# A change to a kernel

A Trainium2 kernel in raw Bass. Each change is traced through the code before it is run; then its result is given, and at the end why.

## The inputs

The reference program's inputs, by name, type and shape:

~~~text
x: float32 [4, 512, 256]
ctx_1024: float32 [4, 512, 256]
mask_Bx1xSxS2_ik1: int32 [4, 1, 512, 512]
L0_xattn_adj: float32 [512, 512]
L0_xattn_Wq: float32 [256, 256]
L0_xattn_bq: float32 [256]
L0_xattn_Wk: float32 [256, 256]
L0_xattn_bk: float32 [256]
L0_xattn_Wv: float32 [256, 256]
L0_xattn_bv: float32 [256]
L0_xattn_Wo: float32 [256, 256]
L0_xattn_bo: float32 [256]
L0_ffn_gate_w: float32 [16, 256]
L0_ffn_Wg: float32 [16, 1024, 256]
L0_ffn_Wu: float32 [16, 1024, 256]
L0_ffn_Wd: float32 [16, 256, 1024]
L0_ffn_Sg: float32 [512, 256]
L0_ffn_Su: float32 [512, 256]
L0_ffn_Sd: float32 [256, 512]
~~~

## The kernel

This version passes the check below. Parts that the changes do not touch are left out, as marked.

~~~python
from contextlib import ExitStack
import concourse.bass as bass
from concourse import mybir
ALU = mybir.AluOpType
ACT = mybir.ActivationFunctionType
F32 = mybir.dt.float32
F32R = mybir.dt.float32r
BF16 = mybir.dt.bfloat16
I32 = mybir.dt.int32
U32 = mybir.dt.uint32
AX = mybir.AxisListType
P = 128
EPS = 1e-5
MASKED = 1e30
LARGEST = 3e38
Q_PART = [0, 0, 0, 1, 1, 2]
K_PART = [0, 1, 2, 0, 1, 0]
PAIR_RUNS = [(0, 3), (3, 5), (5, 6)]
STORES = (len(Q_PART), 3)
BATCH_STEPS = 64
QK_RING = 3
SP_RING = 13
PT_RING = 22
LAG = 7
PV_AT, PV_EVERY = 5, 4
BY_VECTOR = (1, 3, 6, 8, 12, 14)
WARM = {"start": 15, "norm": 12, "softmax": 0}
BY_TENSOR = 2
START = [(-15, "k", 0, "dve", 3), (-13, "xT", 0, "act", 4), (-13, "xT", 1, "act", 5), (-11, "q", 0, "dve", 6),
         (-10, "sk", 0, "act", 3), (-9, "sk", 1, "act", 4), (-8, "q", 1, "dve", 0), (-7, "sq", 0, "act", 5),
         (-6, "sq", 1, "act", 6)]
START_LATER = [(2, "k", 1, "dve"), (5, "v", 0, "dve"), (8, "v", 1, "dve"), (11, "v", 2, "dve"), (14, "v", 3, "dve")]
PROJECTIONS = [6, 8, 12, 15, 39, 42, 55, 57, 60, 63]
FIRST_PROJECTIONS = [17, 19, 22, 26]
DIVISION = 4
OUTPUTS = [22, 24, 26, 28, 31, 33, 45, 47, 49]
LAST_OUTPUTS = [21, 22, 23, 24, 25, 26, 31, 32, 34]
class Job:
    def __init__(self, step, kind, b, i, engine, edge, bank=None):
        self.first = step - (kind in "qk" and not edge)
        self.step, self.kind, self.b, self.i, self.engine = step, kind, b, i, engine
        self.edge, self.bank = edge, bank
def plan_jobs(B):
    jobs = []
    for b in range(B):
# ... lines 46 to 49 left out
        else:
# ... lines 51 to 53 left out
            for step, (kind, i, engine) in zip(steps, kinds):
                jobs.append(Job(at + step, kind, b, i, engine, False))
        last = b == B - 1
        for g in range(4):
            jobs.append(Job(BATCH_STEPS * b + 16 * (g + 2) + DIVISION, "norm", b, g, "dve", last and g == 3))
        at = BATCH_STEPS * (b + 1)
        steps = LAST_OUTPUTS if last else OUTPUTS
        kinds = [("aT", 0, "act"), ("aT", 1, "act"), ("y", 0, "dve"), ("y", 1, "dve"), ("y", 2, "dve"),
                 ("y", 3, "dve"), ("xn2T", 0, "act"), ("xn2T", 1, "act"), ("lg", 0, "dve")]
        for step, (kind, i, engine) in zip(steps, kinds):
            jobs.append(Job(at + step, kind, b, i, engine, last))
    jobs.sort(key=lambda j: j.step)
    norms = [j for j in jobs if j.kind == "norm"]
    for j, before in zip(norms, [None] + norms):
# ... lines 68 to 76 left out
        j.before = held.get(j.bank)
        held[j.bank] = j
    return jobs
def build(nc, x, ctxT, mask, adj, WqT, bq, WkT, bk, WvT, bv, WoT, bo, gateT, WgT, WuT, WdT,
          SgT, SuT, SdT, out):
    T, D = x.shape
    B = mask.shape[0]
    S = T // B
    H = 16
    DH = D // H
    E = gateT.shape[1]
    I = WgT.shape[2]
    IS = SgT.shape[1]
    C = 2 * T // E
    NT = T // P
    QT = S // P
    DC = D // P
    UNITS = B * H * QT
    FIRST = -16
    LAST = UNITS + 37
    x_v = x.rearrange("(n p) d -> p n d", p=P)
    out_v = out.rearrange("(n p) d -> p n d", p=P)
    jobs = plan_jobs(B)
    job = {(j.kind, j.b, j.i): j for j in jobs}
    norms = [(-16, 1, 0, 2, False), (10, 1, 1, 2, True)]
    norms += [(BATCH_STEPS * (b - 1) - 8, 1, b, 4, True) for b in range(2, B)]
# ... lines 103 to 106 left out
    with ExitStack() as ctx:
        def sb(name, shape, dt, stack=ctx, side=None):
            return stack.enter_context(nc.sbuf_tensor(name, shape, dt, side=side))
        def sem(name):
            return ctx.enter_context(nc.semaphore(name))
        q_d = nc.dram_tensor("q_stacks", [B, H, len(Q_PART), DH, S], BF16, kind="Internal").ap()
        k_d = nc.dram_tensor("k_parts", [B, H, 3, DH, S], BF16, kind="Internal").ap()
        xn2_d = nc.dram_tensor("xn2_rows", [T, D], F32, kind="Internal").ap()
        ps_s = [ctx.enter_context(nc.psum_tensor(f"ps_s{i}", [P, 512], F32)) for i in range(3)]
        ps_t = [ctx.enter_context(nc.psum_tensor(f"ps_t{i}", [P, 512], F32)) for i in range(3)]
        ps_u = ctx.enter_context(nc.psum_tensor("ps_u", [P, 512], F32))
        ps_m = ctx.enter_context(nc.psum_tensor("ps_m", [P, 512], F32))
        ident = sb("ident", [P, P], F32)
        logits = sb("logits", [P, NT, E], F32)
        x1 = sb("x1", [P, NT, D], F32)
        same_e = sb("same_e", [P, P], F32)
        earlier = sb("earlier", [P, P], F32)
        slot_row = sb("slot_row", [P, C], BF16)
        att = ExitStack()
        late = ExitStack()
        ctx.enter_context(late)
        ctx.enter_context(att)
        xn2T = sb("xn2T", [P, DC, T], F32, late, "right")
        proj = ExitStack()
        ctx.enter_context(proj)
        wo = sb("w_o", [P, DC, D], F32, proj, "right")
        gate = sb("gate", [P, DC, E], F32, proj, "right")
        bo_b = sb("bo_b", [P, D], F32, proj, "right")
        half = sb("half", [P, QT], F32, proj, "right")
        xn = sb("xn", [P, QT, D], F32, proj, "right")
        stats = sb("stats", [P, QT, 6], F32, proj, "right")
        mv = sb("mv", [P, QT, 2], F32, proj, "right")
        rs = sb("rs", [P, 3, QT], F32, proj, "right")
        us = sb("us", [P, S], F32, proj, "right")
        rc = sb("rc", [P, QT, 4], F32, proj, "right")
        o_sb = sb("o_sb", [P, QT, D], F32, proj, "right")
        attnT = sb("attnT", [P, DC, S], F32, proj, "right")
        ctx_sb = sb("ctx_sb", [P, DC, S], F32, att)
        mk = [sb(f"mk{i}", [P, S], F32, att) for i in range(2)]
        am = [sb(f"am{i}", [P, QT, S], F32, att) for i in range(2)]
        wq, wk, wv = [sb(f"w_{n}", [P, DC, D], F32, att) for n in "qkv"]
        bqk = sb("bqk", [P, 2, DC], F32, att)
        bv_b = sb("bv_b", [P, D], F32, att)
        xlnT = sb("xlnT", [P, DC, S], F32, att)
        q32 = [sb(f"q32_{i}", [P, S], F32, att) for i in range(2)]
        parts = [sb(f"parts{i}", [P, 3, S], BF16, att) for i in range(2)]
# ... lines 153 to 155 left out
        sp = [sb(f"sp{i}", [P, S], F32, att) for i in range(SP_RING)]
# ... lines 157 to 159 left out
        NSEG = NT // 2
        IC = I // P
        PIECES = 4
        PIECE = DC * I // 2
# ... lines 164 to 201 left out
        chosen = sb("chosen", [P, 2 * P], F32, shr)
        proj.close()
        late.close()
        sx_lo = sb("sx_lo", [P, DC, T], F32R, shr, "right")
        shr.close()
        w_hi.append([sb(f"w_hi1_{j}", [P, PIECE], F32R) for j in range(PIECES)])
        w_lo.append([sb(f"w_lo1_{j}", [P, PIECE], F32R) for j in range(PIECES)])
        d_hi = [[sb(f"d_hi{i}_{j}", [P, PIECE], F32R) for j in range(2)] for i in range(2)]
        d_lo = [[sb(f"d_lo{i}_{j}", [P, PIECE], F32R, side="right") for j in range(2)] for i in range(2)]
        x_hi = [x_hi0, sb("x_hi1", [P, DC, C], F32R, side="right")]
        x_lo = [x_lo0, sb("x_lo1", [P, DC, C], F32R, side="right")]
        gl = [sb(f"gl{i}", [P, C], F32, side="right") for i in range(2)]
        hid = [sb(f"hid{i}", [P, 2, C], F32, side="right") for i in range(2)]
        h_hi = [sb(f"h_hi{i}", [P, IC, C], F32R, side="right") for i in range(2)]
        h_lo = [sb(f"h_lo{i}", [P, IC, C], F32R, side="right") for i in range(2)]
# ... lines 217 to 223 left out
        ROUNDS = 15
        AHEAD = [UNITS + 29, UNITS + 36]
# ... lines 226 to 261 left out
        def low_part(eng, e, k, j):
            eng.wait_ge(s_whi, PIECES * e + j + 1)
            eng.tensor_tensor(w_lo[k][j][:, :], raw[j][:, :], w_hi[k][j][:, :].bitcast(F32), ALU.subtract).then_inc(s_wlo, 1)
        def bank_up(m):
            return ps_g[m % len(ps_g)]
        def ps_g_of(k, i):
            return ps_g[(IC * k + i) % len(ps_g)]
        def experts(eng, body):
            for e in range(4):
                body(e, e % 2, e // 2, False)
            with eng.Fori(2, E // 2 - 1) as p:
                for k in range(2):
                    body(2 * p + k, k, p, False)
            for k in range(2):
                body(E - 2 + k, k, E // 2 - 1, True)
# ... lines 277 to 298 left out
        s_ws = sem("output_weights_in")
        s_ident = sem("ident_ready")
        s_setup = sem("setup_done")
        s_pool = sem("pool_chain")
        s_dve = sem("dve_chain")
# ... lines 304 to 321 left out
        s_m = sem("job_filled")
# ... lines 323 to 325 left out
        def by_act(s):
            return s % 16 not in BY_VECTOR
# ... lines 328 to 330 left out
        def products_of(n):
            return 4 * (n // 16) + n % 4 + 1
        def wait_moved(eng, s):
            n = s - LAG + 1
            if act_before[n]:
                eng.wait_ge(s_eva, act_before[n])
            if n - act_before[n]:
                eng.wait_ge(s_evd, n - act_before[n])
        def wait_job(eng, *key):
            j = job[key]
            eng.wait_ge(s_done[j.engine], j.done)
        def parts_made(eng, n):
            eng.wait_ge(*((s_parts0, 6 - 3 * n) if n < 2 else (s_parts, n - 1)))
        def mask_place(b, qt):
            n = QT * b + qt
            if 2 <= n < QT:
                return sp[SP_RING - 1 - n % 2], s_mask0[n - 2], 16
            n -= 2 * (b > 0)
            return mk[n % 2], s_mask[n % 2], 16 * (n // 2 + 1)
        selectors = [t[:, :].bitcast(BF16)[:, 0:3 * BY_TENSOR * 6 * DH].rearrange("p (k h c d) -> p k h c d", k=3, h=BY_TENSOR, d=DH)
                     for t in (sp[SP_RING - 4], sp[SP_RING - 3])]
        def bank(j):
            return (ps_m, ps_s[0], ps_s[1], ps_t[0], ps_t[1], ps_t[2], ps_u)[j.bank]
        block = ctx.enter_context(nc.Block())
        @block.sync
        def _(sp):
            def load_x(b):
                sp.dma_start(x1[:, QT * b:QT * b + QT, :], x_v[:, QT * b:QT * b + QT, :]).then_inc(s_x[b], 16)
            def load_ctx(b):
                if b:
                    wait_job(sp, "v", b - 1, 3)
                sp.dma_start(ctx_sb[:, :, :], ctxT.rearrange("(c p) t -> p c t", p=P)[:, :, S * b:S * b + S]).then_inc(s_cin, 16)
            def load_adj(b):
                if b >= 2:
                    sp.wait_ge(s_added, BATCH_STEPS * (b - 1))
                sp.dma_start(am[b % 2][:, :, :], adj.rearrange("(n p) k -> p n k", p=P)).then_inc(s_adj, 16)
            def load_first_adj(i):
                lo, hi = ((0, 1), (1, 2), (2, QT))[i]
                sp.dma_start(am[0][:, lo:hi, :], adj.rearrange("(n p) k -> p n k", p=P)[:, lo:hi, :]).then_inc(s_adj0[i], 16)
            def load_mask(b, qt):
                if b:
                    sp.wait_ge(s_am, QT * b + qt - 3)
                to, signal, _ = mask_place(b, qt)
                sp.dma_start(to[:, :].bitcast(I32), mask[b, P * qt:P * qt + P, :]).then_inc(signal, 16)
            def store_parts(b, k):
                n = 4 * b + k
                c, which = k // 2, k % 2
                parts_made(sp, n)
                HP = P // DH
                dst, kinds = (k_d, range(3)) if which else (q_d, Q_PART)
                for i, kind in enumerate(kinds):
                    sp.dma_start(dst[b, HP * c:HP * c + HP, i], parts[n % 2][:, kind, :]).then_inc(s_stored[n % 2], 16)
            def load_qk(G):
                b, g = G // 4, G % 4
                for i in range(2):
                    sp.wait_ge(s_stored[i], 16 * STORES[i] * (2 * b + g // 2 + 1))
                if G >= QK_RING:
                    sp.wait_ge(s_score, 16 * (G - QK_RING + 1))
                lo_h = 0 if G else BY_TENSOR
                sp.dma_start(qs[G % QK_RING][:, lo_h:4, :], q_d[b, 4 * g + lo_h:4 * g + 4].rearrange("h k d t -> (k d) h t")).then_inc(s_qkin[G % QK_RING], 16)
                for lo, hi in PAIR_RUNS:
                    src = k_d[b, 4 * g + lo_h:4 * g + 4, 0:hi - lo].rearrange("h k d t -> (k d) h t")
                    sp.dma_start(ks[G % QK_RING][DH * lo:DH * hi, lo_h:4, :], src).then_inc(s_qkin[G % QK_RING], 16)
# ... lines 394 to 408 left out
            for s in range(FIRST, LAST):
                if s == UNITS + 20:
                    sp.wait_ge(s_us, 4 * B)
                    for t, src in zip(sw_raw, (SgT, SuT, SdT)):
                        src = src.rearrange("(c p) f -> p c f", p=P)
                        sp.dma_start(t[:, :].rearrange("p (c f) -> p c f", f=src.shape[2]), src).then_inc(s_swin, 16)
                if s == -1:
                    store_parts(0, 1)
                    store_parts(0, 0)
                    for G in range(2):
                        load_qk(G)
                    for k in range(2, 4):
                        store_parts(0, k)
                    load_qk(2)
                    sp.dma_start(bo_b[:, :], bo.rearrange("(a f) -> a f", a=1).to_broadcast([P, D])).then_inc(s_ws, 16)
                    sp.dma_start(wo[:, :, :], WoT.rearrange("(c p) f -> p c f", p=P)).then_inc(s_ws, 16)
                    sp.dma_start(gate[:, :, :], gateT.rearrange("(c p) f -> p c f", p=P)).then_inc(s_ws, 16)
                b, r = s // BATCH_STEPS + 1, s % BATCH_STEPS
                store_at = (17, 21, 44, 48) if b > 1 else (28, 32, 44, 48)
                if 0 < b < B:
                    if r == (16 if b == 1 else 1):
                        load_ctx(b)
                    if r == 10 and b + 1 < B:
                        load_x(b + 1)
                    if r == 2:
                        load_adj(b)
                    if r in (2, 3, 26, 31):
                        load_mask(b, (2, 3, 26, 31).index(r))
                    if r in store_at:
                        store_parts(b, store_at.index(r))
                if (s + 28) % 16 == 0 and QK_RING <= (s + 28) // 16 < 4 * B:
                    load_qk((s + 28) // 16)
# ... lines 441 to 444 left out
            def load(e, j):
                src = (WgT, WuT)[j % 2][e].rearrange("(c p) i -> p c i", p=P)[:, :, I // 2 * (j // 2):I // 2 * (j // 2) + I // 2]
                sp.dma_start(raw[j][:, :].rearrange("p (c i) -> p c i", c=DC), src).then_inc(s_raw[j], 16)
            def load_down(e, j):
                src = WdT[e].rearrange("(c p) d -> p c d", p=P)[:, IC // 2 * j:IC // 2 * j + IC // 2, :]
                if e:
                    sp.wait_ge(s_dlo, 2 * (e - 1) + j + 1)
                sp.dma_start(wd[j][:, :].rearrange("p (c d) -> p c d", d=D), src).then_inc(s_wd[j], 16)
# ... lines 453 to 466 left out
                        sp.wait_ge(s_wlo, PIECES * (e + 1) + j + 1)
                        load(e + 2, j)
                    if j in (0, 2):
                        load_down(e + 1, j // 2)
        @block.gpsimd
        def _(pool):
            chain = [0]
            def link(ins):
                chain[0] += 1
                ins.then_inc(s_pool, 1)
                pool.wait_ge(s_pool, chain[0])
            link(pool.memset(ident[:, :], 0.0))
            pool.affine_select(out=ident[:, :], in_=ident[:, :], compare_op=ALU.not_equal, fill=1.0,
                               base=0, pattern=[[-1, P]], channel_multiplier=1).then_inc(s_ident, 1)
            pool.memset(half[:, :], -0.5).then_inc(s_setup, 1)
            for t in (sp[SP_RING - 4], sp[SP_RING - 3]):
                i = pool.memset(t[:, :], 0.0)
            link(i)
            pool.wait_ge(s_ident, 1)
            picked = ident[:, 0:BY_TENSOR * DH].rearrange("p (h d) -> p h d", d=DH)
            for kind, (lo, hi) in enumerate(PAIR_RUNS):
                pool.tensor_copy(selectors[0][:, kind, :, lo:hi, :], picked.unsqueeze(2).to_broadcast([P, BY_TENSOR, hi - lo, DH]))
            for c, kind in enumerate(K_PART):
                last = pool.tensor_copy(selectors[1][:, kind, :, c, :], picked)
            last.then_inc(s_sel, 1)
            for i in range(2):
                link(pool.memset(va[i][:, :, :, DH:32], 0.0))
                pool.memset(va[i][:, :, :, DH:DH + 1], 1.0).then_inc(s_setup, 1)
            pool.wait_ge(s_setup, 3)
            def rstd(n):
                pool.wait_ge(s_stat, n + 1)
                link(pool.tensor_scalar(rs[:, 1, :], mv[:, :, 1], EPS, None, ALU.add))
                pool.tensor_tensor(rs[:, 0, :], rs[:, 1, :], half[:, :], ALU.pow).then_inc(s_rstd, 1)
            def split(b, k):
                n = 4 * b + k
                wait_job(pool, "qk"[k % 2], b, k // 2)
                if n >= 2:
                    pool.wait_ge(s_stored[n % 2], 16 * STORES[n % 2] * (n // 2))
                if n in (2, 3):
                    wait_job(pool, ("sq", "sk")[n % 2], 0, BY_TENSOR - 1)
                q, p = q32[n % 2], parts[n % 2]
                link(pool.tensor_copy(p[:, 0, :], q[:, :]))
                link(pool.tensor_tensor(q[:, :], q[:, :], p[:, 0, :], ALU.subtract))
                link(pool.tensor_copy(p[:, 1, :], q[:, :]))
                pool.tensor_tensor(p[:, 2, :], q[:, :], p[:, 1, :], ALU.subtract).then_inc(s_parts, 1)
            def build_am(b, qt):
                m, signal, count = mask_place(b, qt)
                pool.wait_ge(signal, count)
                if b == 0:
                    pool.wait_ge(s_adj0[qt], 16)
                elif qt == 0:
                    pool.wait_ge(s_adj, 16 * b)
                a = am[b % 2][:, qt, :]
                link(pool.tensor_scalar(m[:, :], m[:, :].bitcast(I32), 0.0, MASKED, ALU.is_equal, ALU.mult))
                pool.tensor_tensor(a, m[:, :], a, ALU.subtract).then_inc(s_am, 1)
            def add_bias(b):
                if b == 0:
                    pool.wait_ge(s_ws, 16 * 3)
                pool.wait_ge(s_xn, norm_n[1, b] + 1)
                for t in range(QT * b, QT * b + QT):
                    i = pool.tensor_tensor(x1[:, t, :], x1[:, t, :], bo_b[:, :], ALU.add)
                i.then_inc(s_xb, 1)
            def shared_x_low(b):
                pool.wait_ge(s_sxhi, b + 1)
                x = xn2T[:, :, S * b:S * b + S]
                pool.tensor_tensor(sx_lo[:, :, S * b:S * b + S], x, sx_hi[b % 2][:, :, :].bitcast(F32), ALU.subtract).then_inc(s_sxlo, 1)
            lowered = [0]
            def low_slot():
                kind, b, i = slots[lowered[0]]
                lowered[0] += 1
                if kind == "up":
                    if i == 1 and b + 1 < B:
                        shared_x_low(b + 1)
            for s in range(FIRST, LAST):
# ... lines 541 to 543 left out
                if s == UNITS + 25:
                    pool.wait_ge(s_us, 4 * B)
                    link(pool.iota(tok_int[:, :, :, :], [[P, 2], [2 * P, NSEG], [0, E]], base=0, channel_multiplier=0))
                    link(pool.tensor_copy(route[:, :, :, 0], tok_int[:, :, :, :].rearrange("p h s e -> p (h s) e")))
                    link(pool.iota(tok_int[:, :, :, :], [[0, 2], [0, NSEG], [0, E]], base=0, channel_multiplier=1))
                    link(pool.tensor_copy(route[:, :, :, 1], tok_int[:, :, :, :].rearrange("p h s e -> p (h s) e")))
                    pool.memset(zeros[:, :], 0.0).then_inc(s_const, 1)
                    shared_x_low(0)
                b, r = s // BATCH_STEPS + 1, s % BATCH_STEPS
                split_at = (12, 15, 38, 42) if b > 1 else (23, 27, 38, 42)
                if s == BATCH_STEPS * (B - 1) + 8:
                    for c in range(0, C, P):
                        link(pool.iota(earlier[:, :].bitcast(I32), [[1, P]], base=c + 1, channel_multiplier=0))
                        link(pool.tensor_copy(slot_row[:, c:c + P], earlier[:, :].bitcast(I32)))
                    link(pool.memset(same_e[:, :], 0.0))
                    for m in range(1 - NSEG, NSEG):
                        link(pool.affine_select(out=same_e[:, :], in_=same_e[:, :], compare_op=ALU.not_equal, fill=1.0,
                                                base=-E * m, pattern=[[-1, P]], channel_multiplier=1))
                    link(pool.affine_select(out=earlier[:, :], in_=same_e[:, :], compare_op=ALU.is_gt, fill=0.0,
                                            base=0, pattern=[[1, P]], channel_multiplier=-1))
                if s == -1:
# ... lines 565 to 579 left out
            def gather(e):
                pool.wait_ge(s_idx, e + 1)
                pool.wait_ge(s_xst, 16 * B)
                if e >= 2:
                    pool.wait_ge(s_xgt, e - 1)
                for ch in range(2):
                    pool.indirect_dma_start(out=xg[e % 2][:, ch, :], out_offset=None, in_=xn2_d,
                                            in_offset=bass.IndirectOffsetOnAxis(ap=idx[:, e, ch:ch + 1], axis=0)).then_inc(s_gath[e % 2], 16)
            def scatter(e):
                if e:
                    pool.wait_ge(s_scat, 32 * e)
                pool.wait_ge(s_out, 16 * B)
                for ch in range(2):
                    pool.wait_ge(s_eo, 2 * e + ch + 1)
                    pool.indirect_dma_start(out=out, out_offset=bass.IndirectOffsetOnAxis(ap=idx[:, e, ch:ch + 1], axis=0),
                                            in_=eo[e % 2][:, ch, :], in_offset=None,
                                            compute_op=ALU.add).then_inc(s_scat, 16)
# ... lines 597 to 607 left out
        def _(act):
            def exp(u):
                act.wait_ge(s_added, u + 1)
                act.activation(sp[u % SP_RING][:, :], sp[u % SP_RING][:, :], ACT.Exp, bias=mn[:, u % SP_RING:u % SP_RING + 1], scale=-1.0).then_inc(s_exp, 1)
            def move_pt(s):
                act.wait_ge(s_tr, s - LAG + 1)
                n = s - LAG
                if n >= PT_RING:
                    act.wait_ge(s_pv, products_of(n - PT_RING))
                act.activation(pt[n % PT_RING][:, :], ps_t[s % 3][:, :], ACT.Copy).then_inc(s_eva, 1)
            def empty(j):
                act.wait_ge(s_m, j.n + 1)
                m = bank(j)
                if j.kind == "xT":
                    if j.b:
                        wait_job(act, "k", j.b - 1, 1)
                    i = act.activation(xlnT[:, j.i, :], m[:, :], ACT.Copy)
                if j.kind in ("sk", "sq"):
                    i = act.activation((qs, ks)[j.kind == "sk"][0][:, j.i, :], m[0:6 * DH, :], ACT.Copy)
                if j.kind == "aT":
                    if j.b:
                        wait_job(act, "y", j.b - 1, 3)
                    i = act.activation(attnT[:, j.i, :], m[:, :], ACT.Copy)
                if j.kind == "xn2T":
                    i = act.activation(xn2T[:, j.i, S * j.b:S * j.b + S], m[:, :], ACT.Copy)
                i.then_inc(s_done["act"], 1)
            def high_part(e, k, j):
                act.wait_ge(s_raw[j], 16 * (e + 1))
                if isinstance(e, int) and e == 1:
                    act.wait_ge(s_sdn, NT)
                act.activation(w_hi[k][j][:, :], raw[j][:, :], ACT.Copy).then_inc(s_whi, 1)
            def shared_x_high(b):
                if b >= 2:
                    act.wait_ge(s_up, 8 * (b - 1))
                act.activation(sx_hi[b % 2][:, :, :], xn2T[:, :, S * b:S * b + S], ACT.Copy).then_inc(s_sxhi, 1)
            def split_shared_weights():
                shared_x_high(0)
                act.wait_ge(s_swin, 16 * 3)
                for j in range(2):
                    act.activation(sw_hi[j][:, :], sw_raw[j][:, :], ACT.Copy).then_inc(s_sw, 1)
# ... lines 648 to 661 left out
            for s in range(FIRST, LAST):
# ... lines 663 to 666 left out
                G = (s - PV_AT - 1) // 16 - 1
                if (s - PV_AT) % 16 == 3 * PV_EVERY + 1 and 0 <= G < 4 * B:
                    act.wait_ge(s_pv, 4 * (G + 1))
                    if G:
                        act.wait_ge(s_m, job["norm", (G - 1) // 4, (G - 1) % 4].n + 1)
                    act.activation(us[:, :], ps_u[:, :], ACT.Copy).then_inc(s_us, 1)
                for j in jobs:
# ... lines 674 to 679 left out
            def copy_gathered(e, k):
                act.wait_ge(s_xgt, e + 1)
                act.activation(x_hi[k][:, :, :], ps_x[:, :].rearrange("p (c t) -> p c t", c=DC), ACT.Copy).then_inc(s_xgc, 1)
            def down_high(e, k, j):
                act.wait_ge(s_wd[j], 16 * (e + 1))
                if e >= 2:
                    act.wait_ge(s_dn, e - 1)
                act.activation(d_hi[k][j][:, :], wd[j][:, :], ACT.Copy).then_inc(s_dhi, 1)
            def hidden_high(e, k, m):
                act.wait_ge(s_hid, IC * e + 2 * m + 2)
                act.activation(h_hi[k][:, 2 * m:2 * m + 2, :], hid[m % 2][:, :, :], ACT.Copy).then_inc(s_hhi, 1)
            def expert_out(e):
                act.wait_ge(s_dn, e + 1)
                act.wait_ge(s_idx, e + 1)
                if e == 0:
                    act.wait_ge(s_out, 16 * B)
                if e >= 2:
                    act.wait_ge(s_scat, 32 * (e - 1))
                for ch in range(2):
                    act.activation(eo[e % 2][:, ch, :], ps_dn[e % 2][:, D * ch:D * ch + D], ACT.Copy,
                                   scale=wt[:, e, 1, ch:ch + 1]).then_inc(s_eo, 1)
# ... lines 701 to 725 left out
        def _(dve):
            chain = [0]
            def link(ins):
                chain[0] += 1
                ins.then_inc(s_dve, 1)
                dve.wait_ge(s_dve, chain[0])
            def add_mask(u):
                b, qt = u // BATCH_STEPS, u % 4
                dve.wait_ge(s_score, u + 1)
                if u % BATCH_STEPS < QT:
                    dve.wait_ge(*((s_am0, u - 1) if 2 <= u < QT else (s_am, QT * b + qt + 1 - 2 * (b > 0))))
                if u >= SP_RING:
                    dve.wait_ge(s_tr, 4 * ((u - SP_RING) // 4 + 1))
                dve.tensor_tensor_reduce(sp[u % SP_RING][:, :], ps_s[u % 3][:, :], am[b % 2][:, qt, :], 1.0, LARGEST,
                                         ALU.add, ALU.min, mn[:, u % SP_RING:u % SP_RING + 1]).then_inc(s_added, 1)
            def move_pt(s):
                dve.wait_ge(s_tr, s - LAG + 1)
                n = s - LAG
                if n >= PT_RING:
                    dve.wait_ge(s_pv, products_of(n - PT_RING))
                dve.tensor_copy(pt[n % PT_RING][:, :], ps_t[s % 3][:, :]).then_inc(s_evd, 1)
            def statistics(n, b, t):
                if n:
                    dve.wait_ge(s_xn, n)
                dve.bn_stats(stats[:, t, :], x1[:, QT * b + t, :]).then_inc(s_bn, 1)
            def aggregate(n):
                dve.wait_ge(s_bn, QT * (n + 1))
                for t in range(QT):
                    i = dve.bn_aggr(mv[:, t, :], stats[:, t, :])
                i.then_inc(s_stat, 1)
            def first_am(qt):
                m, signal, count = mask_place(0, qt)
                dve.wait_ge(signal, count)
                dve.wait_ge(s_adj0[2], 16)
                link(dve.tensor_scalar(m[:, :], m[:, :].bitcast(I32), 0.0, MASKED, ALU.is_equal, ALU.mult))
                dve.tensor_tensor(am[0][:, qt, :], m[:, :], am[0][:, qt, :], ALU.subtract).then_inc(s_am0, 1)
            def apply(n, b, t):
                if t == 0:
                    dve.wait_ge(s_rstd, n + 1)
                    link(dve.tensor_tensor(rs[:, 2, :], rs[:, 0, :], rs[:, 0, :], ALU.mult))
                    link(dve.scalar_tensor_tensor(rs[:, 2, :], rs[:, 2, :], -0.5, rs[:, 1, :], ALU.mult, ALU.mult))
                    link(dve.scalar_tensor_tensor(rs[:, 0, :], rs[:, 2, :], 1.5, rs[:, 0, :], ALU.add, ALU.mult))
                if t == 0 and n:
                    _, w, pb, _, _ = norms[n - 1]
                    dve.wait_ge(s_m, job["xT" if w == 1 else "xn2T", pb, 1].n + 1)
                    stored = sum(norm[1] == 2 for norm in norms[:n])
                    if stored:
# ... lines 773 to 777 left out
            def empty(j):
                dve.wait_ge(s_m, j.n + 1)
                m, b, i = bank(j), j.b, j.i
                if j.kind in "qk":
# ... lines 782 to 788 left out
                    scale = -1.0 / DH ** 0.5 if j.kind == "q" else 1.0
                    last = dve.tensor_scalar(q32[n % 2][:, :], m[:, :], bqk[:, which, i:i + 1], scale, ALU.add, ALU.mult)
                if j.kind == "v":
                    if b >= 2:
                        dve.wait_ge(s_pv, 16 * (b - 1))
                    last = dve.tensor_tensor(va[b % 2][:, i, :, 0:DH], m[:, 0:D].rearrange("p (h d) -> p h d", h=H),
                                             bv_b[:, :].rearrange("p (h d) -> p h d", h=H), ALU.add)
                if j.kind == "norm":
                    mm = m[:, :].rearrange("p (q j r) -> p q j r", q=QT, r=32)
                    if b and i == 0:
                        dve.wait_ge(s_m, job["aT", b - 1, 1].n + 1)
                    if j.before_norm:
                        wait_job(dve, *j.before_norm)
                    link(dve.reciprocal(rc[:, :, :], mm[:, :, :, DH]))
                    last = dve.tensor_tensor(o_sb[:, :, 64 * i:64 * i + 64].rearrange("p q (j d) -> p q j d", d=DH),
                                             mm[:, :, :, 0:DH], rc[:, :, :].unsqueeze(3).to_broadcast([P, QT, 4, DH]), ALU.mult)
                if j.kind == "y":
                    if i == 0:
                        dve.wait_ge(s_xb, b + 1)
                    last = dve.tensor_tensor(x1[:, QT * b + i, :], m[:, 0:D], x1[:, QT * b + i, :], ALU.add)
                if j.kind == "lg":
                    last = dve.tensor_copy(logits[:, QT * b:QT * b + QT, :], m[:, 0:QT * E].rearrange("p (q e) -> p q e", e=E))
                last.then_inc(s_done["dve"], 1)
                if j.kind in "qk" and n < 2:
                    wait_job(dve, j.kind, b, i)
                    q, p, made = q32[n], parts[n], 3 * (n == 0)
                    dve.tensor_copy(p[:, 0, :], q[:, :]).then_inc(s_parts0, 1)
                    dve.wait_ge(s_parts0, made + 1)
                    link(dve.tensor_tensor(q[:, :], q[:, :], p[:, 0, :], ALU.subtract))
                    dve.tensor_copy(p[:, 1, :], q[:, :]).then_inc(s_parts0, 1)
                    dve.wait_ge(s_parts0, made + 2)
                    dve.tensor_tensor(p[:, 2, :], q[:, :], p[:, 1, :], ALU.subtract).then_inc(s_parts0, 1)
            def shared_empty(kind, b, i):
                n = 4 * b + i
                if kind == "up":
                    dve.wait_ge(s_up, 2 * n + 2)
                    dve.wait_ge(s_sgl, n + 1)
                    if b >= 2 and i == 0:
                        dve.wait_ge(s_sdn, 4 * (b - 1))
                    dve.tensor_tensor(shid[b % 2][:, i, :], bank_up(2 * n + 1)[:, :], sgl[n % 2][:, :], ALU.mult).then_inc(s_shid, 1)
                else:
                    for qt in (i, i + 1):
                        m = QT * b + qt
                        dve.wait_ge(s_sdn, m + 1)
                        dve.tensor_tensor(x1[:, m, :], (ps_d, ps_x)[m % 2][:, 0:D], x1[:, m, :], ALU.add).then_inc(s_sadd, 1)
            emptied = [0]
            def empty_slot():
                if emptied[0] < len(slots):
                    shared_empty(*slots[emptied[0]])
                    emptied[0] += 1
            for s in range(FIRST, LAST):
                if s in (-11, -6):
                    first_am(2 if s == -11 else 3)
                if s == 0:
                    dve.wait_ge(s_setup, 3)
                if 0 <= s < UNITS:
                    add_mask(s)
                if LAG <= s - 1 < UNITS + LAG and not by_act(s - 1):
                    move_pt(s - 1)
                if s == UNITS + 29:
                    for j in range(2):
                        dve.wait_ge(s_sw, j + 1)
                        dve.tensor_tensor(sw_lo[j][:, :], sw_raw[j][:, :], sw_hi[j][:, :].bitcast(F32), ALU.subtract).then_inc(s_swlo, 1)
                for n, (at, which, b, behind, spread) in enumerate(norms):
                    for t in range(QT):
                        if s == (at - QT + t if spread else at):
                            if which == 1:
                                dve.wait_ge(s_x[b], 16)
                            else:
                                wait_job(dve, "y", b, t)
# ... lines 859 to 868 left out
            def then(ins):
                top[0] += 1
                ins.then_inc(s_top, 1)
                dve.wait_ge(s_top, top[0])
            dve.wait_ge(s_us, 4 * B)
            wait_job(dve, "lg", B - 1, 0)
            then(dve.tensor_reduce(soft1[:, 0, :], logits[:, :, :], AX.X, ALU.max))
            dve.tensor_tensor(soft[:, :, :], logits[:, :, :], soft1[:, 0, :].unsqueeze(2).to_broadcast([P, NT, E]), ALU.subtract).then_inc(s_softin, 1)
            dve.wait_ge(s_softex, 1)
            then(dve.tensor_reduce(soft1[:, 1, :], soft[:, :, :], AX.X, ALU.add))
# ... lines 879 to 895 left out
            for n in range(ROUNDS):
                then(dve.tensor_tensor(cand[:, :].bitcast(I32), theta[:, 0:1].bitcast(I32).to_broadcast([P, 3]), bit[:, :], ALU.bitwise_or))
                for c in range(3):
                    last = dve.tensor_scalar((prefix, above, tied)[c][:, :], ptok[:, :], cand[:, c:c + 1], 0.0, ALU.is_ge, ALU.add, accum_out=cnt[:, c:c + 1])
                last.then_inc(s_cnt, 1)
                then(dve.tensor_scalar(bit[:, :], bit[:, :], 2, None, ALU.logical_shift_right))
                empty_slot()
# ... lines 903 to 929 left out
            def one_hot(e):
                if e >= 2:
                    dve.wait_ge(s_ri, e - 1)
                dve.tensor_tensor(routes_e[e % 2][:, :, :, :], route[:, :, e, :].unsqueeze(2).to_broadcast([P, NT, 2, 5]),
                                  half_of[:, :, e, :].unsqueeze(3).to_broadcast([P, NT, 2, 5]), ALU.mult)
                dve.tensor_tensor(hot[e % 2][:, :, :], slot_row[:, 0:P].unsqueeze(1).to_broadcast([P, NT, P]),
                                  slot_of[:, :, e].unsqueeze(2).to_broadcast([P, NT, P]), ALU.is_equal).then_inc(s_hot, 1)
            def take_routes(e):
                dve.wait_ge(s_ri, e + 1)
                dve.tensor_copy(rt[:, :, :], ps_i[:, 0:10].rearrange("p (c k) -> p c k", k=5)).then_inc(s_rt, 1)
                dve.wait_ge(s_rt, 2 * e + 1)
                dve.tensor_tensor(idx[:, e, :], rt[:, :, 0], rt[:, :, 1], ALU.add)
                dve.tensor_tensor(wt[:, e, 0, :], rt[:, :, 2], rt[:, :, 3], ALU.add).then_inc(s_rt, 1)
                dve.wait_ge(s_rt, 2 * e + 2)
                dve.tensor_tensor(wt[:, e, 1, :], wt[:, e, 0, :], rt[:, :, 4], ALU.add).then_inc(s_idx, 1)
            def gathered_low(e):
                dve.wait_ge(s_xgc, e + 1)
                dve.tensor_tensor(x_lo[e % 2][:, :, :], ps_x[:, :].rearrange("p (c t) -> p c t", c=DC),
                                  x_hi[e % 2][:, :, :].bitcast(F32), ALU.subtract).then_inc(s_xlo, 1)
            def hidden(e, i):
                dve.wait_ge(s_gl, IC * e + i + 1)
                n = IC // 2 * e + i // 2
                if n >= 2 and i % 2 == 0:
                    dve.wait_ge(s_h, n - 1)
                dve.tensor_tensor(hid[i // 2 % 2][:, i % 2, :], ps_g_of(e % 2, i)[:, C:2 * C], gl[i % 2][:, :], ALU.mult).then_inc(s_hid, 1)
            def hidden_low(e, m):
                dve.wait_ge(s_hhi, IC // 2 * e + m + 1)
                dve.tensor_tensor(h_lo[e % 2][:, 2 * m:2 * m + 2, :], hid[m % 2][:, :, :],
                                  h_hi[e % 2][:, 2 * m:2 * m + 2, :].bitcast(F32), ALU.subtract).then_inc(s_h, 1)
            def down_low(e, j):
                dve.wait_ge(s_dhi, 2 * e + j + 1)
                dve.tensor_tensor(d_lo[e % 2][j][:, :], wd[j][:, :], d_hi[e % 2][j][:, :].bitcast(F32), ALU.subtract).then_inc(s_dlo, 1)
# ... lines 962 to 992 left out
        def _(pe):
            def score(u):
                G, h, qt = u // 16, (u // 4) % 4, u % 4
                if G == 0 and h < BY_TENSOR and qt == 0:
                    wait_job(pe, "sk", 0, h)
                    wait_job(pe, "sq", 0, h)
                if u == 4 * BY_TENSOR or (G and u % 16 == 0):
                    pe.wait_ge(s_qkin[G % QK_RING], 16 * 4 * (G // QK_RING + 1))
                if u >= 3:
                    pe.wait_ge(s_added, u - 2)
                pe.matmul(ps_s[u % 3][:, :], qs[G % QK_RING][:, h, P * qt:P * qt + P], ks[G % QK_RING][:, h, :],
                          start=True, stop=True).then_inc(s_score, 1)
            def transposes(s):
                h, kt = (s - LAG) // 4, (s - LAG) % 4
                if kt == 0:
                    pe.wait_ge(s_exp, 4 * h + 4)
                if s - 3 >= LAG:
                    wait_moved(pe, s - 3)
                for qt in range(QT):
                    i = pe.transpose(ps_t[s % 3][:, P * qt:P * qt + P], sp[(4 * h + qt) % SP_RING][:, P * kt:P * kt + P], ident[:, :])
                i.then_inc(s_tr, 1)
            def pv(G, kt):
                if kt == 0 and G:
                    pe.wait_ge(s_us, G)
                if kt == 0 and G % 4 == 0:
                    wait_job(pe, "v", G // 4, 3)
                wait_moved(pe, 4 * (4 * G + 3) + LAG + kt)
                b, g = G // 4, G % 4
                for j in range(4):
                    i = pe.matmul(ps_u[32 * j:32 * j + 32, :], va[b % 2][:, kt, 4 * g + j, :], pt[(16 * G + 4 * j + kt) % PT_RING][:, :],
                                  start=(kt == 0), stop=(kt == 3))
                i.then_inc(s_pv, 1)
            def fill(j, s):
                m, b, i = bank(j), j.b, j.i
                if j.before and s == j.first:
                    pe.wait_ge(s_done[j.before.engine], j.before.done)
                if j.kind in ("xT", "xn2T"):
                    pe.wait_ge(s_xn, norm_n[1 if j.kind == "xT" else 2, b] + 1)
                    for t in range(QT):
                        last = pe.transpose(m[:, P * t:P * t + P], xn[:, t, P * i:P * i + P], ident[:, :])
                if j.kind in "qk":
                    if j.kind == "q":
# ... lines 1035 to 1037 left out
                    if b == 0 and i == 0:
                        pe.wait_ge(s_w if j.kind == "q" else s_wk, 16)
                    w, src = (wq, xlnT) if j.kind == "q" else (wk, ctx_sb)
                    for c in range(DC):
                        if (j.first, j.step)[c] == s:
                            last = pe.matmul(m[:, :], w[:, c, P * i:P * i + P], src[:, c, :], start=(c == 0), stop=(c == DC - 1))
                    if s < j.step:
                        return
                if j.kind in ("sk", "sq"):
# ... lines 1047 to 1049 left out
                    for kind in range(3):
                        if i == 0:
                            pe.wait_ge(s_parts0, 3 * (n == 0) + kind + 1)
                        last = pe.matmul(m[0:6 * DH, :], selectors[n][:, kind, i, :, :].rearrange("p c d -> p (c d)"), parts[n][:, kind, :],
                                         start=(kind == 0), stop=(kind == 2))
                if j.kind == "v":
                    if b == 0 and i == 0:
                        pe.wait_ge(s_wv, 16 * 2)
                    for c in range(DC):
                        last = pe.matmul(m[:, 0:D], ctx_sb[:, c, P * i:P * i + P], wv[:, c, :], start=(c == 0), stop=(c == DC - 1))
                if j.kind == "norm":
                    pe.wait_ge(s_us, 4 * b + i + 1)
                    for t in range(QT):
                        last = pe.transpose(m[:, P * t:P * t + P], us[:, P * t:P * t + P], ident[:, :])
                if j.kind == "aT":
                    wait_job(pe, "norm", b, 3)
                    for t in range(QT):
                        last = pe.transpose(m[:, P * t:P * t + P], o_sb[:, t, P * i:P * i + P], ident[:, :])
                if j.kind == "y":
                    wait_job(pe, "aT", b, 1)
                    if b == 0 and i == 0:
                        pe.wait_ge(s_ws, 16 * 3)
                    for c in range(DC):
                        last = pe.matmul(m[:, 0:D], attnT[:, c, P * i:P * i + P], wo[:, c, :], start=(c == 0), stop=(c == DC - 1))
                if j.kind == "lg":
                    wait_job(pe, "xn2T", b, 1)
                    for t in range(QT):
                        for c in range(DC):
                            last = pe.matmul(m[:, E * t:E * t + E], xn2T[:, c, S * b + P * t:S * b + P * t + P], gate[:, c, :], start=(c == 0), stop=(c == DC - 1))
                last.then_inc(s_m, 1)
            def keep_warm(n):
                for _ in range(n):
                    pe.matmul(ps_s[2][:, 0:P], ident[:, :], ident[:, :], start=True, stop=True)
            def exact(out, a_hi, a_lo, b_hi, b_lo, start, stop):
                pe.matmul(out, a_hi, b_hi, start=start, stop=False)
                pe.matmul(out, a_hi, b_lo, start=False, stop=False)
                return pe.matmul(out, a_lo, b_hi, start=False, stop=stop)
            def shared(kind, b, i):
                if kind == "up":
                    n = 4 * b + i
                    if i == 0:
                        pe.wait_ge(s_sxlo, b + 1)
                    for which in range(2):
                        if b == 0 and i == 0:
# ... lines 1094 to 1097 left out
                        for c in range(DC):
                            at = IS * c + P * i
                            last = exact(bank_up(m)[:, :], sw_hi[which][:, at:at + P], sw_lo[which][:, at:at + P],
                                         sx_hi[b % 2][:, c, :], sx_lo[:, c, S * b:S * b + S], c == 0, c == DC - 1)
                        last.then_inc(s_up, 1)
                else:
                    if b == 0 and i == 0:
                        pe.wait_ge(s_swin, 16 * 3)
                    pe.wait_ge(s_shid, 4 * (b + 1))
                    for qt in (i, i + 1):
# ... lines 1108 to 1110 left out
                        for c in range(IS // P):
                            last = pe.matmul((ps_d, ps_x)[m % 2][:, 0:D], shid[b % 2][:, c, P * qt:P * qt + P],
                                             sw_raw[2][:, D * c:D * c + D], start=(c == 0), stop=(c == IS // P - 1))
                        last.then_inc(s_sdn, 1)
            filled = [0]
            def fill_slot():
                if filled[0] < len(slots):
                    shared(*slots[filled[0]])
                    filled[0] += 1
# ... lines 1120 to 1159 left out
            def routes(e, k):
                pe.wait_ge(s_hot, e + 1)
                if not isinstance(e, int) or e:
                    pe.wait_ge(s_idx, e)
                for n in range(NT):
                    i = pe.matmul(ps_i[:, 0:10], hot[k][:, n, :], routes_e[k][:, n, :, :].rearrange("p c k -> p (c k)"),
                                  start=(n == 0), stop=(n == NT - 1))
                i.then_inc(s_ri, 1)
            def turn_gathered(e, k, p):
                pe.wait_ge(s_gath[k], 32 * (p + 1))
                if not isinstance(e, int) or e:
                    pe.wait_ge(s_xlo, e)
                for c in range(DC):
                    for ch in range(2):
                        i = pe.transpose(ps_x[:, C * c + P * ch:C * c + P * ch + P], xg[k][:, ch, P * c:P * c + P], ident[:, :])
                i.then_inc(s_xgt, 1)
            def down(e, k, i):
# ... lines 1177 to 1188 left out
                if i == IC - 1:
                    m.then_inc(s_dn, 1)
            def body(e, k, p, last):
                first = isinstance(e, int) and e == 0
                pe.wait_ge(s_xlo, e + 1)
# ... lines 1194 to 1220 left out
_OUTS = [((4, 512, 256), "float32")]
def kernel(**inputs):
# ... lines 1223 to 1240 left out
    args = [nc.dram_tensor(f"in_{k}", v.shape, _mybir.dt.from_np(v.dtype), kind="ExternalInput").ap()
            for k, v in arrays.items()]
    out = nc.dram_tensor("out_0", [x.shape[0] * x.shape[1], d], F32, kind="ExternalOutput").ap()
# ... lines 1244 to 1247 left out
~~~

## The check

Each version is built for the chip and then run in the instruction-level simulator with its race detector on. The run must end, and the outputs must be finite and agree with the reference within bounds. A version can fail by a data race, a semaphore race, a deadlock, NaN or inf, wrong values, a read of memory that it has not written, or a refusal by the build. The simulator fills memory that was never written with NaN and refuses most reads of bytes that still belong to an earlier tile.

## Change 1, to the kernel above

~~~diff
--- before.py
+++ after.py
@@ -130,7 +130,7 @@
         proj = ExitStack()
         ctx.enter_context(proj)
         wo = sb("w_o", [P, DC, D], F32, proj, "right")
-        gate = sb("gate", [P, DC, E], F32, proj, "right")
+        gate = sb("gate", [P, DC, 32], F32, proj, "right")
         bo_b = sb("bo_b", [P, D], F32, proj, "right")
         half = sb("half", [P, QT], F32, proj, "right")
         xn = sb("xn", [P, QT, D], F32, proj, "right")
@@ -422,7 +422,8 @@
                     load_qk(2)
                     sp.dma_start(bo_b[:, :], bo.rearrange("(a f) -> a f", a=1).to_broadcast([P, D])).then_inc(s_ws, 16)
                     sp.dma_start(wo[:, :, :], WoT.rearrange("(c p) f -> p c f", p=P)).then_inc(s_ws, 16)
-                    sp.dma_start(gate[:, :, :], gateT.rearrange("(c p) f -> p c f", p=P)).then_inc(s_ws, 16)
+                    sp.wait_ge(s_setup, 4)
+                    sp.dma_start(gate[:, :, 0:E], gateT.rearrange("(c p) f -> p c f", p=P)).then_inc(s_ws, 16)
                 b, r = s // BATCH_STEPS + 1, s % BATCH_STEPS
                 store_at = (17, 21, 44, 48) if b > 1 else (28, 32, 44, 48)
                 if 0 < b < B:
@@ -479,6 +480,7 @@
             pool.affine_select(out=ident[:, :], in_=ident[:, :], compare_op=ALU.not_equal, fill=1.0,
                                base=0, pattern=[[-1, P]], channel_multiplier=1).then_inc(s_ident, 1)
             pool.memset(half[:, :], -0.5).then_inc(s_setup, 1)
+            pool.memset(gate[:, :, E:32], 0.0).then_inc(s_setup, 1)
             for t in (sp[SP_RING - 4], sp[SP_RING - 3]):
                 i = pool.memset(t[:, :], 0.0)
             link(i)
@@ -492,7 +494,7 @@
             for i in range(2):
                 link(pool.memset(va[i][:, :, :, DH:32], 0.0))
                 pool.memset(va[i][:, :, :, DH:DH + 1], 1.0).then_inc(s_setup, 1)
-            pool.wait_ge(s_setup, 3)
+            pool.wait_ge(s_setup, 4)
             def rstd(n):
                 pool.wait_ge(s_stat, n + 1)
                 link(pool.tensor_scalar(rs[:, 1, :], mv[:, :, 1], EPS, None, ALU.add))
@@ -621,6 +623,8 @@
                 if j.kind == "xT":
                     if j.b:
                         wait_job(act, "k", j.b - 1, 1)
+                    if j.b >= 3:
+                        wait_job(act, "lg", j.b - 3, 0)
                     i = act.activation(xlnT[:, j.i, :], m[:, :], ACT.Copy)
                 if j.kind in ("sk", "sq"):
                     i = act.activation((qs, ks)[j.kind == "sk"][0][:, j.i, :], m[0:6 * DH, :], ACT.Copy)
@@ -807,7 +811,11 @@
                         dve.wait_ge(s_xb, b + 1)
                     last = dve.tensor_tensor(x1[:, QT * b + i, :], m[:, 0:D], x1[:, QT * b + i, :], ALU.add)
                 if j.kind == "lg":
-                    last = dve.tensor_copy(logits[:, QT * b:QT * b + QT, :], m[:, 0:QT * E].rearrange("p (q e) -> p q e", e=E))
+                    if b + 2 < B:
+                        dve.wait_ge(s_m, job["q", b + 2, 1].n + 1)
+                    turned = xlnT[:, 0, 0:P]
+                    link(dve.transpose(turned, m[:, 0:P]))
+                    last = dve.tensor_copy(logits[:, QT * b:QT * b + QT, :], turned.rearrange("p (q e) -> p q e", e=32)[:, :, 0:E])
                 last.then_inc(s_done["dve"], 1)
                 if j.kind in "qk" and n < 2:
                     wait_job(dve, j.kind, b, i)
@@ -840,7 +848,7 @@
                 if s in (-11, -6):
                     first_am(2 if s == -11 else 3)
                 if s == 0:
-                    dve.wait_ge(s_setup, 3)
+                    dve.wait_ge(s_setup, 4)
                 if 0 <= s < UNITS:
                     add_mask(s)
                 if LAG <= s - 1 < UNITS + LAG and not by_act(s - 1):
@@ -1073,9 +1081,10 @@
                         last = pe.matmul(m[:, 0:D], attnT[:, c, P * i:P * i + P], wo[:, c, :], start=(c == 0), stop=(c == DC - 1))
                 if j.kind == "lg":
                     wait_job(pe, "xn2T", b, 1)
-                    for t in range(QT):
-                        for c in range(DC):
-                            last = pe.matmul(m[:, E * t:E * t + E], xn2T[:, c, S * b + P * t:S * b + P * t + P], gate[:, c, :], start=(c == 0), stop=(c == DC - 1))
+                    tokens = xn2T[:, :, S * b:S * b + S].rearrange("p c (n j u) -> p c j n u", j=4, u=32)
+                    for c in range(DC):
+                        for j in range(4):
+                            last = pe.matmul(m[32 * j:32 * j + 32, 0:P], gate[:, c, :], tokens[:, c, j, :, :], start=(c == 0), stop=(c == DC - 1))
                 last.then_inc(s_m, 1)
             def keep_warm(n):
                 for _ in range(n):
~~~

### Trace

1. The diff in order.
 - `gate` grows from [P, DC, E] to [P, DC, 32] in `proj`.
 - Sync waits `s_setup` >= 4 before the gate load, which now fills columns 0:E.
 - Pool zeroes columns E:32 and adds a fourth `s_setup` increment.
 - Pool's own wait goes from 3 to 4.
 - ACT's `xT` copy for `j.b >= 3` waits for `lg` of batch b-3.
 - DVE's `lg` branch waits on `s_m` when b+2 < B, transposes `m[:, 0:P]` into `xlnT[:, 0, 0:P]`, then copies from there to `logits`.
 - DVE's setup wait goes to 4.
 - PE's `lg` fill becomes column-tiled matmuls into `m[32j:32j+32, 0:P]`.

2. Shapes. The output (4, 512, 256) gives B=4, S=512, T=2048, D=256; H=16 gives DH=16. QT=4, NT=16, DC=2, UNITS=256 and LAST=293. `same_e` uses diagonals of step E with NSEG=8 over 128 partitions, which agrees with E=16 (C=256 matches the two gathered chunks). So `gate` grows from 128 to 256 bytes per partition, a small growth; the total cannot be formed from the printed lines.

3. `s_setup`. Increments are `half`, `gate`, `va[0]` and `va[1]`, four in all, and every updated wait asks for the full four. Can Sync's wait at s=-1 block Pool? Pool reaches all four increments after waiting only on `s_ident` and its own links, none of which Sync feeds. No cycle forms.

4. Gate bytes. Pool writes columns 16..31, the DMA writes 0..15, and PE reads all 32. The DMA is issued after `s_setup` reached 4, so after the memset finished. PE waits `s_ws` 48 at `y` of batch 0, item 0, before `lg`. All 48 means that all three DMAs have landed, so both halves are ordered before the read.

5. PE's `lg`. For c=0, j=0..3 with start, then c=1 with stop. `tokens` has n=4, j=4, u=32, so each moving operand is [128, 4, 32], 128 columns, and the stationary one is [128, 32]. Output goes to partitions 32j..32j+31. Does start for j=1 clear j=0's partial sum? The Trainium skill's PSUM page says the clear covers one bank times the 32-partition quadrants written, and that groups in different quadrants of one bank are independent. Each quadrant is cleared once at c=0 and accumulates at c=1. `pv` already writes the same column-tile positions. Whether the builder objects to a 2-D output against a 3-D moving operand of equal count is unstated; nothing printed shows a refusal.

6. Layout after the transpose. PSUM [32j+e, 32n+u] holds expert e for token 128n+32j+u. The VectorE page describes DVE's transpose as a grid of independently transposed 32×32 blocks, so `turned[32j+u, 32n+e]` receives it. Viewing the columns as (q e) with e=32 and taking 0:16 puts token tile n at q=n and row 32j+u on the partition. The mapping is right. The source is PSUM and the destination SBUF, both fp32 and both reachable by DVE. `link` makes DVE wait for the transpose before the copy reads it.

7. `xlnT` during the loop. From `load_ctx`, `store_at` and PROJECTIONS, batch b's projections run in window 64(b-1); lines of `plan_jobs` are partly left out. `lg(0)` is at 64+49=113. The window's two later q/k steps are 39 and 42, so `q(2,1)` has been filled by step 106 at the latest. `dve.wait_ge(s_m, job["q", 2, 1].n + 1)` covers its last read. `xT(3)`, near 128+6=134, waits for `lg(0)`. `lg(1)` at 177 waits for `q(3,1)`, near 167 to 170. No later `xT` exists after batch 3. `lg(2)` at 241 has no extra wait, but its own `s_m` count is later than every `q(3)` job's. These trips are ordered, and none waits on a later job.

8. The last trip. `lg(3)` is at 256+34=290 (LAST_OUTPUTS ends in 34), with no wait added because b+2=5. Who owns the `xlnT` bytes then? `xlnT` is allocated in `att`, on the left side, whereas everything the old tail needed (`attnT`, `o_sb`, `us`, `rc`, `xn`, `gate`, `xn2T`) is in `proj` or `late` on the right. The lines closing `att` and placing the next tensors are among those left out (157 to 159 and 164 to 201), but the split and the printed `proj.close(); late.close()` indicate that `att` is given up before them.

9. When does reuse begin? Sync at UNITS+20 executes `sp.wait_ge(s_us, 4 * B)` and loads 12 KiB-scale weights into `sw_raw`. Pool at UNITS+25 also waits `s_us` 4*B, then writes `tok_int`, `route` and `zeros`. DVE makes `sw_lo` at UNITS+29. These waits release when attention is over, before the output jobs of batch 3 at UNITS+21..34. That guard was sufficient for `att` buffers because no tail job touched them; the new transpose at UNITS+34 does.

10. Could the particular `xlnT` bytes be spared? Before it in `att` lie `ctx_sb` 4096, `mk` 4096, `am` 16384, three weights 6144, `bqk` 16 and `bv_b` 1024 bytes: 31760 bytes. The write hits roughly 31760..32272 from the start of `att`. The later phase has shared weights with high and low parts, raw pieces, `wd`, routing and gathered tiles, so an offset that low is likely covered. The exact tile is unseen.

11. Is the late write ordered with a new tile's accesses? DVE passes `s_sw` before `lg(3)`, which orders it after the `sw_raw` loads, in which case it would damage loaded weights. For Pool's routing tensors or the sequence of `raw` and `wd` DMAs, no printed wait ties their writer to `s_done["dve"]` of `lg(3)`, and DVE's `lg` waits only on `s_m`. For the `raw` and `wd` DMAs, that is two unordered writes to the same bytes. ACT's new wait covers `xT` only, and there is no such job for b=6.

12. Weighing. Semaphores, gate padding, matmul groups, block layout and the first three `lg` trips hold. The last trip uses `xlnT` after the point where its memory is released to the expert phase. The likeliest first sign is a data race, with clobbered values or an ownership refusal as alternatives depending on the hidden placement. A pass remains possible if that offset belongs to a tile first written after `lg(3)`. The forecast is failure by a data race.

Verdict before the run: it fails with a data race (chance of passing: 32 in 100).

### Result

The version failed with a data race.

~~~text
RaceCondition: Single-core race (core 0)
WRITE(xlnT) without proper synchronization with prior op WRITE(raw1) that updates piece_in1 to 16, but this WRITE only waited on piece_in1 >= 0. The prior op is SDMA packets on HWDGE queue of SP (qSPDynamicHW) engines 0,1,2,3,4,5,6,7,8,9,10,11,12,13,14,15 (#183 on engine 0).
Prior Instruction I-320 :  SP DMACopy out=[dt.float32@raw1_set:[[1024, 128], [512, 2], [1, 512]]] in=[dt.float32@in_WuT_set:[[1024, 128], [131072, 2], [1, 512]]] queue=qSPDynamicHW mode=Copy oob_is_err=True cce_op=AluOpType.bypass single_packet=False ant_dge_precooked=True  update:S[piece_in1]+=16
Current Instruction I-4710 : DVE StreamTranspose wait:S[job_filled]>=96 out=[dt.float32@xlnT_set:[[1024, 128], [1, 128]]] in=[dt.float32@ps_s1_set:[[512, 128], [1, 128]]]  update:S[dve_chain]++1
~~~

## Trying a fix

Steps 11 and 12 found it: DVE's I-4710, the last `lg`'s write of `xlnT`, has no wait on `piece_in1`, which SP's `raw1` load I-320 raises to 16. The scratch must outlive `lg`; `attnT` in `proj` already serves the tail's `y` jobs.

~~~diff
--- before.py
+++ after.py
@@ -814,5 +814,5 @@
                     if b + 2 < B:
                         dve.wait_ge(s_m, job["q", b + 2, 1].n + 1)
-                    turned = xlnT[:, 0, 0:P]
+                    turned = attnT[:, 0, 0:P]
                     link(dve.transpose(turned, m[:, 0:P]))
                     last = dve.tensor_copy(logits[:, QT * b:QT * b + QT, :], turned.rearrange("p (q e) -> p q e", e=32)[:, :, 0:E])
~~~

DVE's `s_m` wait for `lg` follows every `y` read of `attnT`. The next `aT` follows `norm(b+1, 3)`, whose DVE count includes `lg(b)`, so ACT's overwrite is ordered. The size stays the same, and the two `xlnT` waits become spare but harmless. The remaining risks are a left-out right-side tile first written between the last `y` and `lg(3)`, and values that the race may have hidden; both look small. Chance of passing: 85 in 100.

The patched version passed the check.

The pass confirms that moving the transpose out of `xlnT` removes the reported race; the patched version was not run on a chip. The patch cures the fault and keeps the change's matmuls and block transpose. It leaves two waits that guard nothing now, so they too can go: `dve.wait_ge(s_m, job["q", b + 2, 1].n + 1)` and `wait_job(act, "lg", j.b - 3, 0)`, each with its `if`.

## Why change 1 failed

A DMA's write and another engine's write to the same bytes must be ordered, in either direction, for example by semaphores: the engine waits for the DMA's completion, or the DMA is issued after a wait for the engine's write. The message reports that the last `lg` did not wait for the load of `raw1`. In the first kernel the printed uses of `xlnT` are the `xT` copies and `q` matmuls, none of them an output job after attention. A chip could be harmed: the Trainium skill's DMA page says only the full 16 means the data landed, so either write may destroy the other's bytes.

The trace in hindsight. Steps 8 to 11 decided it. Step 8 says too much in one place: of what the old tail needed, `x1`, `logits` and `ident` lie in neither `proj` nor `late`, but they are not in `att` either, so its conclusion stands. The result settles step 10's open question of which tile lies there: one of the candidates that steps 10 and 11 named. It also settles the form in which the check reports the hazard, a data race; it does not show whether values were clobbered. Steps 8 and 10 rested on the left-out allocation lines, and step 7 partly on `plan_jobs`. The gate padding, column-tiled matmuls and block transpose of steps 3 to 6 stay in the patched version, so the simulator accepts them; step 5's doubt about a refused operand shape closes for the build.

To carry over. When scratch space is borrowed from an existing buffer, check the last loop trip against the stack that owns the buffer: a guard such as `if b + 2 < B` may leave out the trip on which the bytes already belong to a later phase's DMA.
